# A change to a kernel

A Trainium2 kernel in raw Bass. Each change is traced through the code before it is run; then its result is given, and at the end why.

## The inputs

The reference program's inputs, by name, type and shape:

~~~text
x: float32 [6250, 256]
src: int32 [100000]
dst: int32 [100000]
edge_attr_64: float32 [100000, 64]
L0_gnn_eps: float32 []
L0_gnn_ee_w1: float32 [64, 256]
L0_gnn_ee_b1: float32 [256]
L0_gnn_ee_w2: float32 [256, 256]
L0_gnn_ee_b2: float32 [256]
L0_gnn_w1: float32 [256, 1024]
L0_gnn_b1: float32 [1024]
L0_gnn_g1: float32 [1024]
L0_gnn_be1: float32 [1024]
L0_gnn_w2: float32 [1024, 1024]
L0_gnn_b2: float32 [1024]
L0_gnn_g2: float32 [1024]
L0_gnn_be2: float32 [1024]
L0_gnn_w3: float32 [1024, 256]
L0_gnn_b3: float32 [256]
L0_gnn_bn_g: float32 [256]
L0_gnn_bn_b: float32 [256]
L1_gnn_W: float32 [256, 256]
L1_gnn_b: float32 [256]
L1_gnn_a_src: float32 [1, 8, 32]
L1_gnn_a_trg: float32 [1, 8, 32]
~~~

## The kernel

This version passes the check below. Parts that the changes do not touch are left out, as marked.

~~~python
from contextlib import ExitStack
import concourse.bass as bass
from concourse import mybir
F32, F16, I32, I16 = mybir.dt.float32, mybir.dt.float16, mybir.dt.int32, mybir.dt.int16
BF16 = mybir.dt.bfloat16
ALU = mybir.AluOpType
ACT = mybir.ActivationFunctionType
AX = mybir.AxisListType.X
PE, DVE = mybir.EngineType.PE, mybir.EngineType.DVE
P = 128
N, D, E, ED, H = 6250, 256, 100000, 64, 1024
TN = 125
NT = N // TN
CB = 4
BE = CB * P
RING = 4
NB = -(-E // (BE * RING)) * RING
NBP = NB + RING
NCH = NBP * CB
KH, KD = H // P, D // P
HEADS, HD = 8, 32
TW = D + HEADS
AW = D + 2 * HEADS
LN_EPS = 1e-5
SLOPE = 0.2
GUARD = 1e-10
# ... lines 27 to 32 stand in the diff
    with ExitStack() as ctx:
        keep = Memory(nc, ctx)
        dram = {
            "tab0": nc.dram_tensor("tab0_scratch", (N, 2 * D), F16, kind="Internal").ap(),
            "tab1": nc.dram_tensor("tab1_scratch", (N, TW), F32, kind="Internal").ap(),
            "x1": nc.dram_tensor("x1_scratch", (N, D), F32, kind="Internal").ap(),
            "sched": nc.dram_tensor("sched_scratch", (2, NBP + 4), I32, kind="Internal").ap(),
            "spans": nc.dram_tensor("spans_scratch", (NBP + 4, 2), I32, kind="Internal").ap(),
        }
        sb = {"cols_in": keep.sem("cols_in")}
        for name, shape, dt in [
            ("acc", [P, NT, 2 * D], F32),
            ("ident", [P, P], F32), ("iota16", [P, TN], F16),
            ("negbase", [P, NT], F32), ("nodeid", [P, NT], F32),
            ("st", [P, NT, 2 * HEADS], F32),
            ("lneps", [P, 1], F32), ("rstd0", [P, NT], F32), ("nmr0", [P, NT], F32),
            ("srcs", [P, NCH], I32),
        ]:
            sb[name] = keep.sb(name, shape, dt)
# ... lines 52 to 62 stand in the diff
            nodes(nc, t, dram, sb, stale)
        maxima, selfmax, ctrg, x1_tail = edges1(nc, t, dram, sb, keep)
        finish(nc, t, dram, sb, maxima, selfmax, ctrg, x1_tail, out)
class Memory:
    def __init__(self, nc, ctx):
        self.nc, self.ctx, self.sems = nc, ctx, []
    def sb(self, name, shape, dt):
        return self.ctx.enter_context(self.nc.sbuf_tensor(name, shape, dt))
    def ps(self, name, shape, dt=F32):
        return self.ctx.enter_context(self.nc.psum_tensor(name, shape, dt))
    def sem(self, name):
        self.sems.append(self.ctx.enter_context(self.nc.semaphore(name)))
        return self.sems[-1]
def prepare(nc, t, dram, sb):
    with ExitStack() as ctx:
        m = Memory(nc, ctx)
# ... lines 79 to 91 stand in the diff
        ebh = m.sb("ebh", [ED + 2, D], F16)
        stat = m.sb("stat", [TN, NT, 6], F32)
        mv = m.sb("mv", [TN, NT, 2], F32)
        ht = m.sb("ht", [TN, 2, PG, D], F32)
        tb = m.sb("tb", [TN, 2, PG, 2 * D], F16)
        half = NBP // 2
        drow = m.sb("drow", [half, 2, BE], I32)
        ext = m.sb("ext", [half, 4], F32)
        cmp_ = m.sb("cmp_", [half, 4, NT - 1], F32)
        tile = m.sb("tile", [half, 4], F32)
        sched_sb = m.sb("sched_sb", [half, 2, 2], I32)
        spans_sb = m.sb("spans_sb", [half, 2, 2], I32)
        ld_x = [m.sem(f"ld_x{c}") for c in range(CH)]
        ld_small, ld_dst, cols_in = m.sem("ld_small"), m.sem("ld_dst"), sb["cols_in"]
        iotas = m.sem("iotas")
        consts = m.sem("consts")
        eb_split, ewb_done = m.sem("eb_split"), m.sem("ewb_done")
        var_ready, sd_ready, coef_ready = m.sem("var_ready"), m.sem("sd_ready"), m.sem("coef_ready")
        norm_ready, t_ready, hi_ready = m.sem("norm_ready"), m.sem("t_ready"), m.sem("hi_ready")
        tb_ready, t_free = m.sem("tb_ready"), m.sem("t_free")
# ... lines 112 to 117 stand in the diff
        def tiles(c):
            return slice(c * PG, (c + 1) * PG)
        block = ctx.enter_context(nc.Block())
        @block.sync
        def _(sp):
            sp.dma_start(drow[:], t["dst_flat"].rearrange("(p j e) -> p j e", p=half, j=2)).then_inc(ld_dst, 16)
# ... lines 124 to 130 stand in the diff
            sp.dma_start(dram["spans"][0:1], spans_sb[0:1, 0, :]).then_inc(stored, 16)
            for p in range(2):
                line = dram["sched"][p]
                sp.dma_start(line[1:NBP + 1].rearrange("(p j) -> p j", j=2), sched_sb[:, p, :]).then_inc(stored, 16)
                sp.dma_start(line[0:1].unsqueeze(0), sched_sb[0:1, p, 0:1]).then_inc(stored, 16)
            for c in range(CH):
# ... lines 137 to 143 stand in the diff
        def _(pool):
            pool.iota(icol[:], [[1, P]], base=0, channel_multiplier=0).then_inc(iotas, 1)
            pool.iota(idiag[:], [[1, P]], base=0, channel_multiplier=-1).then_inc(iotas, 1)
            pool.iota(ineg[:], [[-TN, NT]], base=0, channel_multiplier=0).then_inc(iotas, 1)
            pool.iota(inode[:], [[TN, NT]], base=0, channel_multiplier=1).then_inc(iotas, 1)
# ... lines 149 to 165 stand in the diff
            act.dma_start(ebr[ED:ED + 2, :], t["L0_gnn_ee_b1"].partition_broadcast(2)).then_inc(ld_small, 16)
            act.dma_start(eps1[:], t["L0_gnn_eps"].partition_broadcast(P)).then_inc(ld_small, 16)
            def deviation(c):
                act.wait_ge(var_ready, c + 1)
                act.activation(rstd[0:TN, tiles(c)], mv[:, tiles(c), 1], ACT.Sqrt, bias=sb["lneps"][0:TN, :]).then_inc(sd_ready, 1)
            def normalised(c):
                act.wait_ge(coef_ready, c + 1)
                for k in range(c * PG, (c + 1) * PG):
                    h = acc[0:TN, k, 0:D]
                    ins = act.activation(h, h, ACT.Relu, bias=nmr[0:TN, k:k + 1], scale=rstd[0:TN, k:k + 1])
                ins.then_inc(norm_ready, 1)
            def high(c):
                act.wait_ge(t_ready, c + 1)
                if c >= 2:
                    act.wait_ge(tb_stored[c % 2], 32 * (c // 2))
                act.activation(tb[:, c % 2, :, 0:D], ht[:, c % 2], ACT.Copy).then_inc(hi_ready, 1)
# ... lines 182 to 191 left out
            act.dma_start(sb["ewb"][ED:ED + 1, :], ebh[ED:ED + 1, :]).then_inc(ewb_done, 16)
            act.wait_ge(ewb_done, 16)
        @block.vector
        def _(dve):
            def settled(ins):
                ins.then_inc(dve_chain, 1)
                dve.wait_ge(dve_chain, 1)
                dve.sem_inc(dve_chain, -1)
# ... lines 200 to 215 left out
            def coefficients(c):
                dve.wait_ge(sd_ready, c + 1)
                settled(dve.reciprocal(rstd[0:TN, tiles(c)], rstd[0:TN, tiles(c)]))
                dve.scalar_tensor_tensor(out=nmr[0:TN, tiles(c)], in0=mv[:, tiles(c), 0], scalar=-1.0, in1=rstd[0:TN, tiles(c)],
                                         op0=ALU.mult, op1=ALU.mult).then_inc(coef_ready, 1)
# ... lines 221 to 224 left out
            def low(c):
                dve.wait_ge(hi_ready, c + 1)
                settled(dve.tensor_tensor(tb[:, c % 2, :, D:2 * D], ht[:, c % 2], tb[:, c % 2, :, 0:D], ALU.subtract))
                dve.sem_inc(tb_ready, 1)
                dve.sem_inc(t_free, 1)
# ... lines 230 to 233 left out
            dve.wait_ge(ld_small, 16 * 6)
            settled(dve.tensor_scalar(eps1[:], eps1[:], 1.0, None, ALU.add))
            settled(dve.tensor_copy(sb["ewa"][:], er[:]))
            settled(dve.tensor_copy(ebh[:], ebr[:]))
            settled(dve.tensor_tensor(sb["ewb"][:], ebr[:], ebh[:], ALU.subtract))
# ... lines 239 to 245 left out
            settled(dve.tensor_scalar(sched_sb[:, 1, :], tile[:, 2:4], 1.0, None, ALU.add))
            dve.tensor_copy(spans_sb[:], sched_sb[:].rearrange("p c j -> p j c")).then_inc(sched_ready, 1)
            for c in range(CH + 2):
                if c >= 2:
                    low(c - 2)
                if 1 <= c < CH:
                    own(c - 1)
                if c + 1 < CH:
                    stats(c + 1)
                    coefficients(c + 1)
            own(CH - 1)
    return range(m.sems[0].num, m.sems[-1].num + 1)
def one_hot16(dve, out, iota_ps, dsts, negbase, b, tile):
    at = dsts[:, bass.ds(CB * (b + 1), CB)].unsqueeze(2).broadcast_to([P, CB, TN])
    return dve.scalar_tensor_tensor(out=out, in0=at, scalar=negbase[:, bass.ds(tile, 1)],
                                    in1=iota_ps.unsqueeze(1).broadcast_to([P, CB, TN]),
                                    op0=ALU.add, op1=ALU.is_equal)
def tiles_of(nc, engine, table, b, n):
    why = "the schedule counts the tile bounds that a dst has passed: 0 to NT - 1, and one more for ends"
    both = []
    for part, least in ((0, 0), (1, 1)):
        _, v = nc.values_load_multi_w_load_instructions(
            table[0:1, part, bass.ds(b + 1, n)], engines=[engine], min_val=least, max_val=NT - 1 + part,
            skip_runtime_bounds_check_because=why)
        both.append(v)
    return list(zip(*both))
def edges0(nc, t, dram, sb):
    with ExitStack() as ctx:
        m = Memory(nc, ctx)
# ... lines 275 to 282 stand in the diff
        eab = m.sb("eab", [P, 2, BE], F16)
        eah = m.sb("eah", [ED + 2, 2, BE], F16)
        rh = m.sb("rh", [P, 2, CB, D], F16)
        rl = m.sb("rl", [P, 2, CB, D], F16)
        hot = m.sb("hot", [P, 3, CB, TN], F16)
        w = sb["w"]
        centred = m.sb("centred", [P, H], F32)
# ... lines 290 to 295 stand in the diff
        sum_ps = m.ps("sum_ps", [TN, 3, 2 * D])
        iota_ps = m.ps("e_iota_ps", [P, TN])[:]
        ld_tab = m.sem("ld_tab")
        rows_ready = [m.sem(f"rows_ready{s}") for s in range(DEEP)]
        ea_ready = [m.sem(f"ea_ready{s}") for s in range(2)]
        ea_free = m.sem("ea_free")
        ones_ready = m.sem("ones_ready")
        ea_high = m.sem("ea_high")
        ea_split = m.sem("ea_split")
        mlp_done = m.sem("mlp_done")
# ... lines 306 to 308 left out
        rows_free = m.sem("rows_free")
        x_chain = m.sem("x_chain")
        hot_ready = m.sem("hot_ready")
        sum_done = m.sem("sum_done")
        xhot_ready = m.sem("xhot_ready")
        xsum_done = m.sem("xsum_done")
        chain_sem = m.sem("e_chain")
# ... lines 316 to 325 stand in the diff
        def _(sp):
            sp.dma_start(table[:, :, 0:NBP + 1], dram["sched"][:, 0:NBP + 1].unsqueeze(0)).then_inc(ld_tab, 16)
            def load(b, s):
                eb = t["edge_t"][bass.ds(b, 1)].rearrange("a d e -> (a d) e")
                sp.dma_start(ea[0:ED, s, :], eb).then_inc(ea_ready[s], 16)
                sp.dma_start(ea[ED:P, s, :], eb).then_inc(ea_ready[s], 16)
            def turn(i):
                for u in range(RING):
                    sp.wait_ge(ea_free, 1)
                    sp.sem_inc(ea_free, -1)
                    load(RING * i + u + 1, (u + 1) % 2)
            def load_row(r):
                sp.dma_start(whole(r), t["w_rows"][bass.ds(r, 1)].rearrange("a p n -> (a p) n")).then_inc(w_loaded, 16)
            load(0, 0)
            sp.sem_inc(ea_free, 1)
# ... lines 341 to 367 stand in the diff
                act.wait_ge(ea_ready[s], 32)
                act.sem_inc(ea_ready[s], -32)
                act.activation(eab[:, s, :], ea[:, s, :], ACT.Copy).then_inc(ea_high, 1)
                act.activation(eah[0:ED, s, :], ea[0:ED, s, :], ACT.Copy).then_inc(ea_high, 1)
# ... lines 372 to 379 stand in the diff
                act.activation(half(r, 0), centred[:], ACT.Copy).then_inc(w_high, 1)
            def turn():
                for u in range(RING):
                    s = u % 2
                    high_parts(1 - s)
                    act.wait_ge(mlp_done, 1)
                    act.sem_inc(mlp_done, -1)
                    act.wait_ge(r_free, 1)
# ... lines 388 to 398 stand in the diff
        @block.tensor
        def _(pe):
            def edge_mlp(s):
                pe.wait_ge(ea_split, 1)
                pe.sem_inc(ea_split, -1)
                pe.sem_inc(ea_free, 1)
                for k in range(CB):
                    e = slice(k * P, (k + 1) * P)
# ... lines 407 to 417 stand in the diff
            pe.wait_ge(ld_tab, 16)
# ... lines 419 to 446 stand in the diff
                dve.wait_ge(ea_high, 2)
                dve.sem_inc(ea_high, -2)
                dve.tensor_tensor(eab[ED:P, s, :], ea[ED:P, s, :], eab[ED:P, s, :], ALU.subtract).then_inc(ea_split, 1)
            def add(s, lo):
                dve.wait_ge(chain_sem, 1)
                dve.sem_inc(chain_sem, -1)
                dve.wait_ge(sum_done, 1)
                dve.sem_inc(sum_done, -1)
                a = acc[0:TN, bass.ds(lo, 1), :].rearrange("p a c -> p (a c)")
                dve.tensor_tensor(a, a, sum_ps[:, s, :], ALU.add).then_inc(chain_sem, 1)
            def used():
                dve.sem_inc(r_free, 1)
                dve.sem_inc(rows_free, 1)
            def extra_hot(b, x):
                one_hot16(dve, hot[:, 2], iota_ps, dsts, negbase, b, x).then_inc(xhot_ready, 1)
            def add_extra(x):
                dve.wait_ge(xsum_done, 1)
                dve.sem_inc(xsum_done, -1)
                ax = acc[0:TN, bass.ds(x, 1), :].rearrange("p a c -> p (a c)")
                dve.tensor_tensor(ax, ax, sum_ps[:, 2, :], ALU.add).then_inc(x_chain, 1)
                dve.wait_ge(x_chain, 1)
                dve.sem_inc(x_chain, -1)
            def main_hot(b, s, lo):
                one_hot16(dve, hot[:, s], iota_ps, dsts, negbase, b, lo).then_inc(hot_ready, 1)
            def low_activations(s):
                dve.wait_ge(r_high, 1)
                dve.sem_inc(r_high, -1)
                dve.scalar_tensor_tensor(out=rl[:, s].rearrange("p k d -> p (k d)"), in0=mlp_ps[:, s].rearrange("p k d -> p (k d)"),
                                         scalar=0.0, in1=rh[:, s].rearrange("p k d -> p (k d)"),
                                         op0=ALU.max, op1=ALU.subtract).then_inc(r_split, 1)
# ... lines 477 to 497 left out
            dve.memset(wmean[:, KD + KH:WROWS], 0.0).then_inc(w_chain, 1)
            dve.wait_ge(w_chain, 1)
            dve.sem_inc(w_chain, -1)
# ... lines 501 to 504 left out
            def turn(i):
                tiles = tiles_of(nc, DVE, table, RING * i - 1, RING + 2)
                for u in range(RING):
                    b, s = RING * i + u, u % 2
                    if u or not isinstance(i, int):
                        advance(b, s, *tiles[u], tiles[u + 2][0])
                    else:
                        low_parts(1 - s)
                        low_activations(s)
                        main_hot(b + 1, 1 - s, tiles[u + 2][0])
            def row_mean(r):
                dve.wait_ge(w_loaded, 16)
                dve.sem_inc(w_loaded, -16)
                dve.tensor_reduce(wsum[:], whole(r), AX, ALU.add).then_inc(w_chain, 1)
                dve.wait_ge(w_chain, 1)
# ... lines 520 to 525 stand in the diff
                dve.tensor_tensor(half(r, 1), centred[:], half(r, 0), ALU.subtract).then_inc(w_split, 1)
            turn(0)
            for _ in range(4):
# ... lines 529 to 535 stand in the diff
            add((NB - 1) % 2, lo)
            with dve.If(end > lo + 1):
                with dve.Fori(lo + 1, end) as x:
                    extra_hot(NB - 1, x)
                    add_extra(x)
            dve.wait_ge(w_split, 1)
def nodes(nc, t, dram, sb, stale):
    with ExitStack() as ctx:
        m = Memory(nc, ctx)
        acc, ident, lneps, rstd0, nmr0 = sb["acc"], sb["ident"], sb["lneps"], sb["rstd0"], sb["nmr0"]
# ... lines 546 to 552 left out
        cols = {n: pack[:, j * KH:(j + 1) * KH] for j, n in enumerate(("b1", "g1", "be1", "b2", "g2", "be2"))}
        acol = pack[:, 6 * KH:6 * KH + 2 * KD].rearrange("p (c k) -> p c k", k=KD)
        bcol, eb1 = (pack[:, 6 * KH + q * KD:6 * KH + (q + 1) * KD] for q in (2, 3))
        csum = m.sb("csum", [P, 2], F32)
        bpack = m.sb("bpack", [TN, 3 * D + AW], F32)
        bc = {n: bpack[:, j * D:(j + 1) * D] for j, n in enumerate(("b3", "bn_g", "bn_b"))}
        baug = bpack[:, 3 * D:]
        ur = m.sb("ur", [TN, 2, 2 * D], F32)
        rt = m.sb("rt", [P, KD, TN], F32)
        hh = m.sb("hh", [P, KD, TN], F16)
        hl = m.sb("hl", [P, KD, TN], F16)
        z = [m.sb(f"z{j}", [P, KH, TN], F32) for j in (1, 2)]
        a = [m.sb(f"a{j}", [P, KH, TN], F32) for j in (1, 2)]
        room = z[1][:].rearrange("p k n -> p (k n)")
        o1, o2 = KD * D, KD * (D + TN)
        wt = room[:, 0:o1].rearrange("p (k n) -> p k n", n=D)
        bcb = room[:, o1:o2].rearrange("p (k n) -> p k n", n=TN)
        att = room[:, o2:o2 + KD * 2 * HEADS].rearrange("p (k n) -> p k n", n=2 * HEADS)
        ah = [m.sb(f"ah{j}", [P, n, KH, TN], F16) for j, n in ((1, 2), (2, 1))]
        al = [m.sb(f"al{j}", [P, n, KH, TN], F16) for j, n in ((1, 2), (2, 1))]
# ... lines 573 to 592 left out
        def sem(n):
            return m.sem("n_" + n)
# ... lines 595 to 629 left out
        def bodies(eng, body):
            first, last = 4, NT - 2
# ... lines 632 to 642 left out
        def _(sp):
# ... lines 644 to 647 left out
            def body(i, p):
                if has(i, 2):
                    sp.wait_ge(hx_free, 1)
                    sp.sem_inc(hx_free, -1)
                    sp.dma_start(hx[:, p, 1, :], one(x_v, i - 2)).then_inc(hx_ready[p], 16)
                if has(i, 3):
                    sp.wait_ge(x1_ready, 1)
                    sp.sem_inc(x1_ready, -1)
                    sp.dma_start(one(x1_v, i - 3), x1[:]).then_inc(x1_stored, 16)
                if has(i, 4):
                    sp.wait_ge(prow_ready, 1)
                    sp.sem_inc(prow_ready, -1)
                    sp.dma_start(one(tab_v, i - 4), prow[:, 0:TW]).then_inc(prow_stored, 16)
# ... lines 661 to 664 left out
        def _(pool):
            def turnable(i, p):
                pool.tensor_copy(ur[:, p, :], acc[0:TN, bass.ds(i, 1), :].rearrange("p a c -> p (a c)")).then_inc(ur_ready, 1)
# ... lines 668 to 671 left out
            def settled(ins):
                ins.then_inc(pool_chain, 1)
                pool.wait_ge(pool_chain, 1)
                pool.sem_inc(pool_chain, -1)
            def folded(j):
# ... lines 677 to 680 left out
                pool.tensor_tensor(ssq[j], a[j][:, 0, :], a[j][:, 1, :], ALU.add).then_inc(ssq_ready[j], 1)
            def body(i, p):
                if has(i, 0):
                    pool.wait_ge(ur_free, 1)
                    pool.sem_inc(ur_free, -1)
                if has(i, 0, 2):
                    turnable(i + 2, p)
                if has(i, 0):
                    pool.tensor_copy(acc[0:TN, bass.ds(i, 1), 0:TW].rearrange("p a c -> p (a c)"), zero[0:TN, :].broadcast_to([TN, TW]))
                if has(i, 0):
                    folded(0)
                if has(i, 3):
                    pool.wait_ge(o_normed, 1)
                    pool.sem_inc(o_normed, -1)
                    settled(pool.tensor_tensor(o[1 - p], o[1 - p], bc["bn_g"][:], ALU.mult))
                    pool.tensor_tensor(o[1 - p], o[1 - p], bc["bn_b"][:], ALU.add).then_inc(o_scaled, 1)
                if has(i, 2):
                    pool.wait_ge(h0_ready, 1)
                    pool.sem_inc(h0_ready, -1)
                    pool.tensor_tensor(hx[:, p, 0, :], hx[:, p, 0, :], bc["b3"][:], ALU.add).then_inc(hb_ready, 1)
                if has(i, 1):
                    folded(1)
# ... lines 703 to 707 left out
        def _(pe):
            def turn(i, p):
                pe.wait_ge(ur_ready, 1)
                pe.sem_inc(ur_ready, -1)
                for k in range(KD):
                    ins = pe.transpose(t_ps[:, k, :], ur[:, p, D + k * P:D + (k + 1) * P], ident[0:TN, 0:TN])
                ins.then_inc(t_done, 1)
            def products(out, hi, lo, whi, wlo, n, ks=None, rows=False):
                for k in ks or range(n):
                    for q, (x_, w_) in enumerate(((hi, whi), (lo, whi), (hi, wlo))):
                        lhs, rhs = (x_(k), w_(k)) if rows else (w_(k), x_(k))
# ... lines 719 to 755 left out
            def bias_sums():
# ... lines 757 to 759 left out
                pe.matmul(y_ps[:, KH:2 * KH], ones[:], cols["b2"][:], start=True, stop=True).then_inc(csum_done, 1)
# ... lines 761 to 778 left out
            def body(i, p):
# ... lines 780 to 827 left out
                if has(i, 2):
                    output(range(FIRST, KH)).then_inc(y_done, 1)
# ... lines 830 to 833 left out
        def _(act):
            act.dma_start(pack[:], t["cols_pack"]).then_inc(ld_cols, 16)
            act.dma_start(bpack[:, 0:4 * D], t["rows_pack"].partition_broadcast(TN)).then_inc(ld_rows, 16)
# ... lines 837 to 843 left out
            def biased(j, b, half):
                act.wait_ge(z_done[j], 1)
                act.sem_inc(z_done[j], -1)
                for k in range(4 * half, 4 * half + 4):
                    ins = act.activation(z[j][:, k, :], z_ps[j][:, half, (k % 4) * TN:(k % 4 + 1) * TN], ACT.Identity,
                                         bias=cols[b][:, k:k + 1], scale=(1.0, 1.0 / WS)[j])
                if half:
                    ins.then_inc((act_chain, z2_ready)[j], 1)
            def deviation(j):
                act.wait_ge(var_done[j], 1)
                act.sem_inc(var_done[j], -1)
                act.activation(rstd[j][:], v_ps[j], ACT.Sqrt, bias=lneps[:]).then_inc(sd_ready[j], 1)
            def row_deviation(j):
                act.wait_ge(row_var[j], 1)
                act.sem_inc(row_var[j], -1)
                act.activation(rrow[:, j:j + 1], mv3[:, j, 1:2], ACT.Sqrt, bias=lneps[0:TN, :]).then_inc(row_coef[j], 1)
# ... lines 860 to 873 left out
            def high(j, slot):
                act.wait_ge(act_chain, 1)
                act.sem_inc(act_chain, -1)
                act.activation(ah[j][:, slot], a[j][:], ACT.Copy).then_inc(ah_ready[j], 1)
            def high_h():
                act.wait_ge(h_done, 1)
                act.sem_inc(h_done, -1)
                act.activation(hh[:], h_ps, ACT.Copy, scale=1.0 / WS).then_inc(hh_ready, 1)
# ... lines 882 to 884 left out
            def body(i, p):
                if has(i, 0, 1):
                    turned(i + 1)
                if has(i, 0):
                    biased(0, "b1", 0)
                if has(i, 2):
                    deviation(1)
                if has(i, 0):
                    biased(0, "b1", 1)
                if has(i, 3):
                    row_deviation(0)
                if has(i, 0):
                    squares()
                if has(i, 4):
                    act.wait_ge(g_done, 1)
                    act.sem_inc(g_done, -1)
                    act.activation(h2t[:], g_ps, ACT.Relu).then_inc(h2t_ready, 1)
                if has(i, 2):
                    activated(1, "g2", "be2")
                    high(1, 0)
                if has(i, 0):
                    deviation(0)
                if has(i, 1):
                    biased(1, "b2", 0)
                if has(i, 2):
                    act.wait_ge(hx_ready[p], 16)
                    act.sem_inc(hx_ready[p], -16)
                    act.activation(hx[:, p, 0, :], hx[:, p, 1, :], ACT.Relu, bias=sb["nmr0"][0:TN, bass.ds(i - 2, 1)],
                                   scale=sb["rstd0"][0:TN, bass.ds(i - 2, 1)]).then_inc(h0_ready, 1)
                if has(i, 3):
                    row_deviation(1)
                if has(i, 1):
                    biased(1, "b2", 1)
                if has(i, 0):
                    activated(0, "g1", "be1", high_h if has(i, 0, 1) else None)
                    high(0, p)
            bodies(act, body)
        @block.vector
        def _(dve):
            def settled(ins):
                ins.then_inc(chain_sem, 1)
                dve.wait_ge(chain_sem, 1)
                dve.sem_inc(chain_sem, -1)
            dve.memset(ones[:], 1.0 / H).then_inc(ones_ready, 1)
# ... lines 929 to 960 left out
            def squares():
                dve.wait_ge(z2_ready, 1)
                dve.sem_inc(z2_ready, -1)
                dve.tensor_tensor(a[1][:], z[1][:], z[1][:], ALU.mult).then_inc(sq_ready[1], 1)
# ... lines 965 to 969 left out
            def inverse(j, read=None):
# ... lines 971 to 974 left out
                dve.reciprocal(rstd[j][:], rstd[j][:]).then_inc(rstd_ready, 1)
            def scaled(j):
                dve.wait_ge(rstd_ready, 1)
                dve.sem_inc(rstd_ready, -1)
                dve.tensor_tensor(z[j][:], z[j][:], rstd[j][:].unsqueeze(1).broadcast_to([P, KH, TN]), ALU.mult).then_inc(zn_ready[j], 1)
            def low(j, slot):
                dve.wait_ge(ah_ready[j], 1)
                dve.sem_inc(ah_ready[j], -1)
                dve.tensor_tensor(al[j][:, slot], a[j][:], ah[j][:, slot], ALU.subtract).then_inc(a_split[j], 1)
# ... lines 984 to 988 left out
            def low_h():
                dve.wait_ge(hh_ready, 1)
                dve.sem_inc(hh_ready, -1)
                dve.scalar_tensor_tensor(out=hl[:], in0=h_ps, scalar=1.0 / WS, in1=hh[:],
                                         op0=ALU.mult, op1=ALU.subtract).then_inc(h_split, 1)
            low_h()
            score_parts()
            def body(i, p):
# ... lines 997 to 1013 left out
                if has(i, 3):
                    dve.bn_aggr(mv3[:, 0, :], st3[:, 0, :]).then_inc(row_var[0], 1)
# ... lines 1016 to 1038 left out
                if has(i, 3):
                    chain_done()
                    dve.bn_aggr(mv3[:, 1, :], st3[:, 1, :]).then_inc(row_var[1], 1)
# ... lines 1042 to 1057 left out
                if has(i, 4):
# ... lines 1059 to 1061 left out
                    dve.tensor_copy(sb["st"][0:TN, bass.ds(i - 4, 1), :].rearrange("p a c -> p (a c)"), prow[:, D:AW]).then_inc(st_kept, 1)
# ... lines 1063 to 1065 left out
def split3(dve, chain_sem, x, parts, rest):
# ... lines 1067 to 1069 left out
    dve.tensor_tensor(rest, x, parts[0], ALU.subtract).then_inc(chain_sem, 1)
# ... lines 1071 to 1075 left out
    dve.tensor_tensor(parts[2], rest, parts[1], ALU.subtract).then_inc(chain_sem, 1)
# ... lines 1077 to 1087 left out
def edges1(nc, t, dram, sb, keep):
# ... lines 1089 to 1092 left out
    with ExitStack() as ctx:
        m = Memory(nc, ctx)
        acc, iota16, negbase, nodeid, ident, st = (
            sb["acc"], sb["iota16"], sb["negbase"], sb["nodeid"], sb["ident"], sb["st"])
        KT = TN + 1
        TC = 2 * HEADS
        PAIR = RING // 2
        DEEP = 2 * RING
        srcs = sb["srcs"]
        dsts = m.sb("a_dsts", [P, NCH + CB], F32)
        table = m.sb("table1", [1, NBP + 4, 2], I32)
# ... lines 1104 to 1111 left out
        rows = m.sb("a_rows", [P, DEEP, CB, TW], F32)
# ... lines 1113 to 1125 left out
        sum_ps = [m.ps(f"sum{s}_ps", [TN, TW]) for s in range(3)]
# ... lines 1127 to 1135 left out
        rows_ready = [m.sem(f"a_rows_ready{s}") for s in range(DEEP)]
        rows_in = m.sem("a_rows_in")
        rows_free = m.sem("a_rows_free")
# ... lines 1139 to 1145 left out
        sum_done = m.sem("a_sum_done")
        xhot_ready = m.sem("a_xhot_ready")
        xsum_done = m.sem("a_xsum_done")
        max_read = m.sem("max_read")
        lines = m.sem("a_lines")
# ... lines 1151 to 1162 left out
        def await_(eng, sem, i, u, k=0, n=1):
# ... lines 1164 to 1172 left out
        def _(sp):
            dst_rows = t["dst_flat"].rearrange("(b r e) -> b (r e)", r=PAIR, e=BE)
            def load(pair, h):
                sp.dma_start(dstb[:, h * PAIR:(h + 1) * PAIR, :].rearrange("p r e -> p (r e)"),
                             dst_rows[bass.ds(pair, 1)].broadcast_to([P, PAIR * BE])).then_inc(dstb_ready[h], 16)
# ... lines 1178 to 1216 left out
        def _(act):
# ... lines 1218 to 1221 left out
            def scaled(tile, heads):
                for h in heads:
                    f = slice(h * HD, (h + 1) * HD)
                    ins = act.activation(hs[:, f], hs[:, f], ACT.Copy,
                                         scale=pself[:, bass.ds(tile, 1), h:h + 1].rearrange("p a c -> p (a c)"))
# ... lines 1227 to 1240 left out
            def body(i, u):
                s = u % 2
                if has(i, u, 1):
                    await_(act, d_ready, i, u)
                    exponents(1 - s, (u + 1) % RING)
                if u:
                    if u == 1:
                        loaded()
                    scaled(i, range(HEADS)[3 * (u - 1):3 * u])
            rounds(act, body)
        @block.tensor
        def _(pe):
            def targets(out, h, tile, first):
                for k in range(CB):
                    lhs = hot_t[0:KT, h, k * P:(k + 1) * P]
# ... lines 1256 to 1265 left out
            def sums(out, h, row):
                for k in range(CB):
                    ins = pe.matmul(out[:], hot[:, h, k, :], feat[:, row, k, :], start=(k == 0), stop=(k == CB - 1))
                return ins
# ... lines 1270 to 1289 left out
            early = spans_of(nc, PE, table, 0, 3)
# ... lines 1291 to 1296 left out
            def body_of(spans):
                def body(i, u):
                    s = u % 2
                    if has(i, u, -1):
                        other_sums((u - 1) % RING, *spans[u])
                    await_(pe, feat_ready, i, u)
                    sums(sum_ps[s], u, u).then_inc(sum_done, 1)
                    if has(i, u, 3):
                        await_(pe, hot_t_ready, i, u)
                        await_(pe, ht_free, i, u)
                        prepared(1 - s, (u + 3) % RING, *spans[u + 4])
# ... lines 1308 to 1320 left out
        def _(dve):
            def settled(ins):
                ins.then_inc(chain_sem, 1)
                dve.wait_ge(chain_sem, 1)
                dve.sem_inc(chain_sem, -1)
# ... lines 1326 to 1348 left out
            def add(slot, tile):
# ... lines 1350 to 1356 left out
            def edge_hot(slot, b, tile):
                at = dsts[:, bass.ds(CB * (b + 1), CB)].unsqueeze(2).broadcast_to([P, CB, TN])
# ... lines 1359 to 1382 left out
            early = spans_of(nc, DVE, table, 0, 3)
# ... lines 1384 to 1415 left out
            def body_of(spans, half):
                def body(i, u):
# ... lines 1418 to 1453 left out
                    if has(i, u, -1):
                        lo, end = spans[u]
# ... lines 1456 to 1488 left out
            lo, end = spans_of(nc, DVE, table, NB - 1, 1)[0]
# ... lines 1490 to 1498 left out
def finish(nc, t, dram, sb, maxima, selfmax, ctrg, x1_tail, out):
    with ExitStack() as ctx:
        m = Memory(nc, ctx)
        acc, ident = sb["acc"], sb["ident"]
# ... lines 1503 to 1507 left out
        top = m.sb("top", [P, 1], F32)
        FB = 5
# ... lines 1510 to 1522 left out
        def _(sp):
            out_v = out.rearrange("(t p) c -> p t c", p=TN)
            for i in range(steps):
                tiles = slice(i * FB, (i + 1) * FB)
# ... lines 1527 to 1551 left out
        def _(dve):
            def settled(ins):
                ins.then_inc(chain_sem, 1)
                dve.wait_ge(chain_sem, 1)
                dve.sem_inc(chain_sem, -1)
# ... lines 1557 to 1575 left out
            for i in range(steps):
                tiles = slice(i * FB, (i + 1) * FB)
# ... lines 1578 to 1589 left out
def kernel(**inputs):
# ... lines 1591 to 1597 left out
    rows = [np.asarray(inputs[f"L0_gnn_w{k}"]).reshape(-1, P, H) for k in (1, 2)]
# ... lines 1599 to 1615 left out
~~~

## The check

Each version is built for the chip and then run in the instruction-level simulator with its race detector on. The run must end, and the outputs must be finite and agree with the reference within bounds. A version can fail by a data race, a semaphore race, a deadlock, NaN or inf, wrong values, a read of memory that it has not written, or a refusal by the build. The simulator fills memory that was never written with NaN and refuses most reads of bytes that still belong to an earlier tile.

## Change 1, to the kernel above

~~~diff
--- before.py
+++ after.py
@@ -27,6 +27,9 @@
 WS = 64.0
 PG = 5
 WROWS = KD + KH + KH * D // H
+RAW_AT = 3
+def early(r):
+    return RING + NB // RING // WROWS * RING * r + RAW_AT
 FAR = -1.0e30
 CAP = 87.0
 def build(nc, t, out):
@@ -52,11 +55,12 @@
         with ExitStack() as first:
             layer0 = Memory(nc, first)
             for name, shape, dt in [
-                ("w", [P, WROWS, 2, H], F16),
+                ("w", [P, WROWS + 1, 2, H], F16),
             ]:
                 sb[name] = layer0.sb(name, shape, dt)
             with ExitStack() as edge_mlp:
-                for name, shape, dt in [("ewa", [P, D], F16), ("ewb", [ED + 2, D], F16), ("dsts", [P, NCH + CB], F32)]:
+                for name, shape, dt in [("ewa", [P, D], F16), ("ewb", [ED + 2, D], F16), ("dsts", [P, NCH + CB], F32),
+                                        ("b2bc", [P, D], F32)]:
                     sb[name] = Memory(nc, edge_mlp).sb(name, shape, dt)
                 stale = prepare(nc, t, dram, sb)
                 edges0(nc, t, dram, sb)
@@ -79,13 +83,14 @@
         acc, rstd, nmr = sb["acc"], sb["rstd0"], sb["nmr0"]
         CH = NT // PG
         HALF = 112
+        AHEAD, BESIDE = 14, 2
         icol = m.sb("icol", [P, P], I32)
         idiag = m.sb("idiag", [P, P], I32)
         ineg = m.sb("ineg", [P, NT], I32)
         inode = m.sb("inode", [P, NT], I32)
         ithr = m.sb("ithr", [P, NT - 1], I32)
         thr = m.sb("thr", [P, NT - 1], F32)
-        b2bc = m.sb("p_b2bc", [TN, D], F32)
+        b2bc = sb["b2bc"]
         eps1 = m.sb("eps1", [P, 1], F32)
         er = m.sb("er", [P, D], F32)
         ebr = m.sb("ebr", [ED + 2, D], F32)
@@ -112,6 +117,7 @@
         tb_stored = [m.sem(f"tb_stored{s}") for s in range(2)]
         dve_chain = m.sem("p_dve_chain")
         sched_ready, stored = m.sem("sched_ready"), m.sem("p_stored")
+        srcs_in, raw_in = m.sem("srcs_in"), m.sem("raw_in")
         x_v = t["x"].rearrange("(t p) c -> p t c", p=TN)
         tb_v = dram["tab0"].rearrange("(t p) c -> p t c", p=TN)
         splits = (slice(0, HALF), slice(HALF, TN))
@@ -124,7 +130,8 @@
             for c in range(CH):
                 for rows in splits:
                     sp.dma_start(acc[rows, tiles(c), 0:D], x_v[rows, tiles(c), :]).then_inc(ld_x[c], 16)
-            sp.dma_start(sb["srcs"][:], t["src_cols"]).then_inc(stored, 16)
+                if c == 0:
+                    sp.dma_start(sb["srcs"][:], t["src_cols"]).then_inc(srcs_in, 16)
             sp.wait_ge(sched_ready, 1)
             sp.sem_inc(sched_ready, -1)
             sp.dma_start(dram["spans"][1:NBP + 1].rearrange("(p j) c -> p (j c)", j=2), spans_sb[:].rearrange("p j c -> p (j c)")).then_inc(stored, 16)
@@ -137,7 +144,7 @@
                 sp.wait_ge(tb_ready, c + 1)
                 for rows in splits:
                     sp.dma_start(tb_v[rows, tiles(c), :], tb[rows, c % 2]).then_inc(tb_stored[c % 2], 16)
-            sp.wait_ge(stored, 112)
+            sp.wait_ge(stored, 96)
             for s in range(2):
                 sp.wait_ge(tb_stored[s], 32 * (CH // 2))
         @block.gpsimd
@@ -149,17 +156,29 @@
             pool.iota(ithr[:], [[TN, NT - 1]], base=TN, channel_multiplier=0).then_inc(iotas, 1)
             pool.dma_start(sb["dsts"][:], t["dst_cols"]).then_inc(cols_in, 16)
             pool.memset(acc[:, 0:NT // 2, D:2 * D], 0.0)
+            def raw_rows(first, n):
+                for q in range(first, min(first + n, CB * WROWS)):
+                    r, k = divmod(q, CB)
+                    room = sb["w"][:, r + 1].rearrange("p q n -> p (q n)").bitcast(F32)
+                    at = CB * early(r) + k
+                    pool.indirect_dma_start(room[:, k * D:(k + 1) * D], None, t["x"],
+                                            bass.IndirectOffsetOnAxis(ap=sb["srcs"][:, at:at + 1], axis=0)).then_inc(raw_in, 16)
+            pool.wait_ge(srcs_in, 16)
+            raw_rows(0, AHEAD)
             pool.wait_ge(ld_small, 16 * 6)
             for c in range(CH):
+                raw_rows(AHEAD + BESIDE * c, BESIDE)
                 pool.wait_ge(norm_ready, c + 1)
                 if c >= 2:
                     pool.wait_ge(t_free, c - 1)
-                pool.tensor_tensor(ht[:, c % 2], acc[0:TN, tiles(c), 0:D], b2bc[:].unsqueeze(1).broadcast_to([TN, PG, D]),
+                pool.tensor_tensor(ht[:, c % 2], acc[0:TN, tiles(c), 0:D], b2bc[0:TN, :].unsqueeze(1).broadcast_to([TN, PG, D]),
                                    ALU.add).then_inc(t_ready, 1)
+            raw_rows(AHEAD + BESIDE * CH, CB * WROWS)
             pool.wait_ge(cols_in, 16)
+            pool.wait_ge(raw_in, 16 * CB * WROWS)
         @block.scalar
         def _(act):
-            act.dma_start(b2bc[:], t["L0_gnn_ee_b2"].partition_broadcast(TN)).then_inc(ld_small, 16)
+            act.dma_start(b2bc[:], t["L0_gnn_ee_b2"].partition_broadcast(P)).then_inc(ld_small, 16)
             act.dma_start(er[0:ED, :], t["L0_gnn_ee_w1"]).then_inc(ld_small, 16)
             act.dma_start(er[ED:2 * ED, :], t["L0_gnn_ee_w1"]).then_inc(ld_small, 16)
             act.dma_start(ebr[0:ED, :], t["L0_gnn_ee_w1"]).then_inc(ld_small, 16)
@@ -275,8 +294,10 @@
         acc, iota16, negbase, ewa, ewb = sb["acc"], sb["iota16"], sb["negbase"], sb["ewa"], sb["ewb"]
         srcs = sb["srcs"]
         dsts = sb["dsts"]
-        DEEP = 6
-        FULL, REST = divmod(NB, DEEP)
+        DEEP = 5
+        TURN = NB // RING // WROWS * RING
+        assert NB == RING + TURN * WROWS and (TURN - 1) % DEEP == 0
+        rows_at = [b for b in range(NB) if b < RING or (b - RING) % TURN != RAW_AT]
         table = sb["st"][0:1].rearrange("p t c -> p (t c)")[:, 0:2 * (NBP + 4)].bitcast(I32).rearrange("p (c n) -> p c n", c=2)
         rows = m.sb("rows", [P, DEEP, CB, 2 * D], F16)
         ea = m.sb("ea", [P, 2, BE], F32)
@@ -290,6 +311,10 @@
         wsum = m.sb("wsum", [P, 1], F32)
         wneg = m.sb("wneg", [P, 1], F32)
         wmean = m.sb("wmean", [P, WROWS], F32)
+        xst = m.sb("xst", [P, CB, 6], F32)
+        xmv = m.sb("xmv", [P, CB, 2], F32)
+        xr = m.sb("xr", [P, CB], F32)
+        xn = m.sb("xn", [P, CB], F32)
         TURNS = (NB // RING - 1) // WROWS
         assert 1 + WROWS * TURNS == NB // RING
         mlp_ps = m.ps("mlp_ps", [P, 2, CB, D])
@@ -316,10 +341,15 @@
         w_loaded, w_taken = m.sem("w_loaded"), m.sem("w_taken")
         wneg_ready, w_centred, w_high, w_split = m.sem("wneg_ready"), m.sem("w_centred"), m.sem("w_high"), m.sem("w_split")
         w_chain = m.sem("w_chain")
+        xvar_ready, xsd_ready, xcoef_ready = m.sem("xvar_ready"), m.sem("xsd_ready"), m.sem("xcoef_ready")
+        xrelu_ready, xb_ready, xhigh_ready = m.sem("xrelu_ready"), m.sem("xb_ready"), m.sem("xhigh_ready")
+        raw_split, raw_used = m.sem("raw_split"), m.sem("raw_used")
         def whole(r):
             return w[:, bass.ds(r, 1)].rearrange("p a q n -> p (a q n)").bitcast(F32)
         def half(r, q):
             return w[:, bass.ds(r, 1), q, :].rearrange("p a n -> p (a n)")
+        def raw(r, k):
+            return whole(r)[:, k * D:(k + 1) * D]
         lines = m.sem("e_lines")
         block = ctx.enter_context(nc.Block())
         @block.sync
@@ -341,27 +371,28 @@
             load_row(0)
             turn(0)
             with sp.Fori(0, WROWS - 1) as r:
-                with sp.Fori(0, TURNS // 2) as k:
+                with sp.Fori(0, TURNS - 1) as k:
                     turn(TURNS * r + k + 1)
                 sp.wait_ge(w_taken, 1)
                 sp.sem_inc(w_taken, -1)
+                sp.wait_ge(raw_used, 1)
+                sp.sem_inc(raw_used, -1)
                 load_row(r + 1)
-                with sp.Fori(TURNS // 2, TURNS) as k:
-                    turn(TURNS * r + k + 1)
+                turn(TURNS * r + TURNS)
             with sp.Fori(NB // RING - TURNS, NB // RING) as i:
                 turn(i)
         @block.gpsimd
         def _(pool):
             pool.memset(eah[ED:ED + 2, :, :], 1.0).then_inc(ones_ready, 1)
-            for b in range(NB):
-                if b >= DEEP:
-                    pool.wait_ge(rows_free, b - DEEP + 1)
+            for n, b in enumerate(rows_at):
+                if n >= DEEP:
+                    pool.wait_ge(rows_free, rows_at[n - DEEP] + 1)
                 for k in range(CB):
                     c = CB * b + k
                     pool.indirect_dma_start(
-                        rows[:, b % DEEP, k, :], None, dram["tab0"],
+                        rows[:, n % DEEP, k, :], None, dram["tab0"],
                         bass.IndirectOffsetOnAxis(ap=srcs[:, c:c + 1], axis=0),
-                    ).then_inc(rows_ready[b % DEEP], 16)
+                    ).then_inc(rows_ready[n % DEEP], 16)
         @block.scalar
         def _(act):
             def high_parts(s):
@@ -372,8 +403,6 @@
             def row(r):
                 act.wait_ge(wneg_ready, 1)
                 act.sem_inc(wneg_ready, -1)
-                act.wait_ge(w_split, 1)
-                act.sem_inc(w_split, -1)
                 act.activation(centred[:], whole(r), ACT.Identity, bias=wneg[:], scale=WS).then_inc(w_centred, 1)
                 act.wait_ge(w_centred, 1)
                 act.sem_inc(w_centred, -1)
@@ -388,11 +417,26 @@
                     act.sem_inc(r_free, -1)
                     act.activation(rh[:, s].rearrange("p k d -> p (k d)"), mlp_ps[:, s].rearrange("p k d -> p (k d)"),
                                    ACT.Relu).then_inc(r_high, 1)
+            def raw_high(r):
+                act.wait_ge(xvar_ready, 1)
+                act.sem_inc(xvar_ready, -1)
+                act.activation(xr[:], xmv[:, :, 1], ACT.Sqrt, bias=sb["lneps"][:]).then_inc(xsd_ready, 1)
+                act.wait_ge(w_split, 1)
+                act.sem_inc(w_split, -1)
+                act.wait_ge(xcoef_ready, 1)
+                act.sem_inc(xcoef_ready, -1)
+                for k in range(CB):
+                    ins = act.activation(centred[:, k * D:(k + 1) * D], raw(r, k), ACT.Relu, bias=xn[:, k:k + 1], scale=xr[:, k:k + 1])
+                ins.then_inc(xrelu_ready, 1)
+                act.wait_ge(xb_ready, 1)
+                act.sem_inc(xb_ready, -1)
+                act.activation(half(r, 0), centred[:], ACT.Copy).then_inc(xhigh_ready, 1)
             act.sem_inc(r_free, 2)
             act.sem_inc(w_split, 1)
             high_parts(0)
             turn()
             with act.Fori(0, WROWS) as r:
+                raw_high(r + 1)
                 with act.Fori(0, TURNS):
                     turn()
                 row(r)
@@ -407,11 +451,11 @@
                     pe.matmul(mlp_ps[:, s, k, :], eab[:, s, e], ewa[:], start=True, stop=False)
                     ins = pe.matmul(mlp_ps[:, s, k, :], eah[:, s, e], ewb[:], start=False, stop=True)
                 ins.then_inc(mlp_done, 1)
-            def sums(out, h, ring, s):
+            def sums(out, h, high, low, s):
                 for k in range(CB):
                     lhs = hot[:, h, k, :]
-                    pe.matmul(out[:, 0:D], lhs, rows[:, ring, k, 0:D], start=(k == 0), stop=False, skip_group_check=True)
-                    pe.matmul(out[:, 0:D], lhs, rows[:, ring, k, D:2 * D], start=False, stop=False, skip_group_check=True)
+                    pe.matmul(out[:, 0:D], lhs, high(k), start=(k == 0), stop=False, skip_group_check=True)
+                    pe.matmul(out[:, 0:D], lhs, low(k), start=False, stop=False, skip_group_check=True)
                     pe.matmul(out[:, D:2 * D], lhs, rh[:, s, k, :], start=False, stop=False, skip_group_check=True)
                     ins = pe.matmul(out[:, D:2 * D], lhs, rl[:, s, k, :], start=False, stop=(k == CB - 1), skip_group_check=True)
                 return ins
@@ -419,28 +463,46 @@
             pe.wait_ge(ones_ready, 1)
             pe.sem_inc(ones_ready, -1)
             edge_mlp(0)
-            def body(tiles, i, u):
+            def gathered(ring):
+                return lambda k: rows[:, ring, k, 0:D], lambda k: rows[:, ring, k, D:2 * D]
+            def resident(r):
+                return lambda k: half(r, 0)[:, k * D:(k + 1) * D], lambda k: half(r, 1)[:, k * D:(k + 1) * D]
+            def body(span, u, high, low, landed):
                 s = u % 2
                 edge_mlp(1 - s)
-                lo, end = tiles[u]
+                lo, end = span
                 pe.wait_ge(hot_ready, 1)
                 pe.sem_inc(hot_ready, -1)
                 pe.wait_ge(r_split, 1)
                 pe.sem_inc(r_split, -1)
-                pe.wait_ge(rows_ready[u], 16 * CB * (i + 1))
-                sums(sum_ps[:, s, :], s, u, s).then_inc(sum_done, 1)
+                landed()
+                sums(sum_ps[:, s, :], s, high, low, s).then_inc(sum_done, 1)
                 with pe.If(end > lo + 1):
                     with pe.Fori(lo + 1, end):
                         pe.wait_ge(xhot_ready, 1)
                         pe.sem_inc(xhot_ready, -1)
-                        sums(sum_ps[:, 2, :], 2, u, s).then_inc(xsum_done, 1)
-            with pe.Fori(0, FULL) as i:
-                tiles = tiles_of(nc, PE, table, DEEP * i, DEEP)
-                for u in range(DEEP):
-                    body(tiles, i, u)
-            tiles = tiles_of(nc, PE, table, DEEP * FULL, REST)
-            for u in range(REST):
-                body(tiles, FULL, u)
+                        sums(sum_ps[:, 2, :], 2, high, low, s).then_inc(xsum_done, 1)
+            def from_ring(span, u, n, turn=None):
+                ring, full = n % DEEP, n // DEEP + 1
+                if turn is not None:
+                    full = (TURN - 1) // DEEP * turn + full
+                body(span, u, *gathered(ring), lambda: pe.wait_ge(rows_ready[ring], 16 * CB * full))
+            def from_room(span, u, r):
+                def landed():
+                    pe.wait_ge(raw_split, 1)
+                    pe.sem_inc(raw_split, -1)
+                body(span, u, *resident(r), landed)
+            tiles = tiles_of(nc, PE, table, 0, RING)
+            for u in range(RING):
+                from_ring(tiles[u], u, u)
+            with pe.Fori(0, WROWS) as r:
+                for j in range(TURN):
+                    if j % RING == 0:
+                        tiles = tiles_of(nc, PE, table, TURN * r + (RING + j), RING)
+                    if j == RAW_AT:
+                        from_room(tiles[j % RING], j, r + 1)
+                    else:
+                        from_ring(tiles[j % RING], j, RING + j - (j > RAW_AT), r)
         @block.vector
         def _(dve):
             def low_parts(s):
@@ -520,6 +582,28 @@
                 dve.sem_inc(w_chain, -1)
                 dve.sem_inc(w_taken, 1)
                 dve.tensor_tensor(wneg[:], wsum[:], wmean[:, bass.ds(r, 1)], ALU.mult).then_inc(wneg_ready, 1)
+            def settled(ins):
+                ins.then_inc(w_chain, 1)
+                dve.wait_ge(w_chain, 1)
+                dve.sem_inc(w_chain, -1)
+            def raw_low(r):
+                for k in range(CB):
+                    ins = dve.bn_stats(xst[:, k, :], raw(r, k))
+                settled(ins)
+                for k in range(CB):
+                    ins = dve.bn_aggr(xmv[:, k, :], xst[:, k, :])
+                ins.then_inc(xvar_ready, 1)
+                dve.wait_ge(xsd_ready, 1)
+                dve.sem_inc(xsd_ready, -1)
+                settled(dve.reciprocal(xr[:], xr[:]))
+                dve.scalar_tensor_tensor(out=xn[:], in0=xmv[:, :, 0], scalar=-1.0, in1=xr[:], op0=ALU.mult, op1=ALU.mult).then_inc(xcoef_ready, 1)
+                dve.wait_ge(xrelu_ready, 1)
+                dve.sem_inc(xrelu_ready, -1)
+                h = centred[:].rearrange("p (k d) -> p k d", k=CB)
+                dve.tensor_tensor(h, h, sb["b2bc"][:].unsqueeze(1).broadcast_to([P, CB, D]), ALU.add).then_inc(xb_ready, 1)
+                dve.wait_ge(xhigh_ready, 1)
+                dve.sem_inc(xhigh_ready, -1)
+                dve.tensor_tensor(half(r, 1), centred[:], half(r, 0), ALU.subtract).then_inc(raw_split, 1)
             def row_low(r):
                 dve.wait_ge(w_high, 1)
                 dve.sem_inc(w_high, -1)
@@ -529,7 +613,11 @@
                 dve.sem_inc(lines, 1)
             with dve.Fori(0, WROWS) as r:
                 row_mean(r)
-                with dve.Fori(0, TURNS) as k:
+                raw_low(r + 1)
+                with dve.Fori(0, TURNS // 2) as k:
+                    turn(TURNS * r + k + 1)
+                dve.sem_inc(raw_used, 1)
+                with dve.Fori(TURNS // 2, TURNS) as k:
                     turn(TURNS * r + k + 1)
                 row_low(r)
             lo, end = tiles_of(nc, DVE, table, NB - 1, 1)[0]
~~~

### Trace

1. Hunks in order.
 - `RAW_AT`, `early(r)`: new index helpers.
 - `w` grows from `WROWS` to `WROWS + 1` rows. `b2bc` moves from `prepare` to the scope around `prepare` and `edges0`, now on P partitions.
 - `prepare`: `srcs` loads after the first x chunk on `srcs_in`, `stored` wait 112 becomes 96, and Pool gathers raw x rows into `w[:, r+1]` on `raw_in`.
 - `edges0`: `DEEP` 6 to 5, `rows_at`, tiles `xst`, `xmv`, `xr`, `xn`, and eight semaphores.
 - SP: `load_row` comes after three turns and a `raw_used` wait. Pool: the ring skips resident batches.
 - Act: `raw_high`, with the `w_split` wait moved there. PE: `from_ring` and `from_room`. DVE: `raw_low` and the `raw_used` increment.

2. Constants. `NB` = 49*4 = 196, `NBP` = 200, `NCH` = 800, `WROWS` = 2+8+2 = 12, `TURNS` = 4. `TURN` = 49//12*4 = 16. The assert needs 196 = 4+16*12, true, and 15 % 5 = 0, true. `early(r)` = 7+16r gives 7, 23, ..., 183, and `rows_at` drops exactly those batches. Indices agree.

3. Are all raw rows fetched before use? `raw_rows(0, 14)`, ten calls of 2 reaching 34, then the remainder to `CB * WROWS` = 48. The closing wait is 16*48 = 768, the full count of every gather, so the shared semaphore does no harm. `srcs` is complete after `pool.wait_ge(srcs_in, 16)`. Remaining `stored` DMAs: two for spans and four for sched, so 6*16 = 96. Closed.

4. `b2bc` on 128 partitions: the load is `partition_broadcast(P)`, and Pool reads `b2bc[0:TN, :]` after `ld_small` reaches 96. DVE in `edges0` reads all 128 after that block. Bytes are written under that name. Closed.

5. Ring slots on Pool and PE. Pool position n uses slot n % 5. First PE batches: n = 0..3, wait 64. In block r, j = 0 gives n = 4, slot 4, full = 1+3r. j = 3 is resident. j = 4 gives n = 7, slot 2, full = 2+3r. j = 15 gives n = 18, slot 3, full = 4+3r. Each block adds 15 fills, 3 per slot, matching `(TURN - 1) // DEEP * turn`. Pool reuses a slot after `rows_free` reaches `rows_at[n - DEEP] + 1`; `used()` counts resident batches too, so the threshold is in batch numbers as needed. Closed.

6. Does `raw_low`/`raw_high` hold its order? `bn_stats` is settled before `bn_aggr`; `xvar_ready` releases the Sqrt; `xsd_ready` releases a settled reciprocal; `xcoef_ready` releases the four Relus. These read `raw(r, k)` into `centred`. DVE adds `b2bc`, `xb_ready` releases the Copy into `half(r, 0)`, and `xhigh_ready` releases the subtraction into `half(r, 1)`. Both overwrites of the raw fp32 bytes follow all reads. The two halves hold 1024 columns each, and `resident` slices k*D in both. The value is Relu of the normalised row plus b2, the same formula as `tab0`. Operands are SBUF, with [P, 1] scale and bias. Closed.

7. `centred` is shared with `row(r)`, whose `w_split` wait was removed. Could `row(r)` overwrite it while DVE still subtracts in `raw_low(r + 1)`? PE waits `raw_split` before the sums of batch 16r+7; DVE adds those after `sum_done` and `used()` gives `r_free`. Act consumes four turns of `r_free`, up to batch 16r+19, before `row(r)`. The chain orders the write. In the other direction, `raw_high` waits `w_split` from `row_low(r - 1)`; the first is covered by `act.sem_inc(w_split, 1)`. Twelve are consumed of thirteen, leaving one for the final DVE wait. Closed.

8. Room reuse by `load_row(r + 1)`. DVE increments `raw_used` after turns 4r+1 and 4r+2, hence after batch 16r+8, where the sums of 16r+7 are collected; the body of `advance` is left out. SP waits after turn 4r+3. Row 12 is never loaded with weights, as r ends at 10. `w_taken` and `raw_used` each get 12 increments and 11 decrements. Closed on the printed lines.

9. Deadlock? At block r, Act waits in `raw_high` for DVE, which has finished turn 4r. That turn needs only Act's own turn 4r and PE. `row_mean(r)` needs row r, loaded during block r-1 after a `raw_used` that does not depend on that load. PE stops at batch 16r+7 for `raw_split`, which needs only DVE and Act. No cycle. How `stale` semaphores are cleared is left out.

10. Space in `edges0`, bytes per partition.
 - Keep: acc 102400, ident 512, iota16 250, negbase and nodeid 400, st 3200, lneps 4, rstd0 and nmr0 400, srcs 3200. Sum 110366.
 - `w`: 13*2*1024*2 = 53248, giving 163614.
 - ewa 512, ewb 512, dsts 804*4 = 3216, b2bc 1024, giving 168878.
 - rows 5*4*512*2 = 20480, ea 4096, eab 2048, eah 2048, rh 4096, rl 4096, hot 3000, centred 4096: 43960.
 - wsum 4, wneg 4, wmean 48, xst 96, xmv 32, xr 16, xn 16: 216.
 - Total 168878 + 43960 + 216 = 213054.
 The Trainium skill's SBUF page gives 224 KiB active less 16 KiB for the DMA-descriptor scratch: 229376 - 16384 = 212992. The total exceeds this by 62 bytes.

11. Is a term counted twice or missing? `table` is a view of `st`, so it costs nothing. The tiles of `prepare` are released with its own ExitStack. The ewa, ewb, dsts and b2bc stack is still open during `edges0`. The version before: `w` 4096 less, `rows` 4096 more, no b2bc (1024), no x tiles (160): 213054 - 1184 = 211870, which fits with 1122 to spare. That agrees with the passing kernel. The growth of 1184 is larger than the room of 1122. Padding each tensor could only add. The page writes "≈208 KiB" for the remainder, so a margin of 62 bytes leaves some doubt.

12. Space in `prepare`: 168878 plus about 31400, near 200300. It fits, so `edges0` is where allocation would stop.

13. Weighing. Ordering, counts, ring arithmetic and values all close. The riskiest new access, the weight load over a resident room, is closed by `sp.wait_ge(raw_used, 1)`. The one fault found is the allocation of `edges0` at 213054 bytes against 212992, met at build time before anything runs. The forecast is a refusal for lack of space, with doubt only over the exact limit.

Verdict before the run: the build refuses it (chance of passing: 32 in 100).

### Result

The version was refused by the build.

~~~text
AssertionError: ran out of SBUF while allocating tensor centred (dt.float32[128, 1024]); need 4096B, have 3944B (base=225400, top=229344)
  line 1701, in kernel: build(nc, t, out)
  line 66, in build: edges0(nc, t, dram, sb)
  line 310, in edges0: centred = m.sb("centred", [P, H], F32)
  line 74, in sb: return self.ctx.enter_context(self.nc.sbuf_tensor(name, shape, dt))
~~~

## Trying a fix

Steps 10 and 11 found this: `centred` needs 4096 bytes and has 3944, 225400 to 229344. `b2bc` and the x tiles outgrow `edges0`. Bytes of `st` past `table` can hold `b2bc`. The longer `w` likely squeezes `nodes` too; its spare row can hold `ur`.

~~~diff
--- before.py
+++ after.py
@@ -60,7 +60,7 @@
                 sb[name] = layer0.sb(name, shape, dt)
             with ExitStack() as edge_mlp:
-                for name, shape, dt in [("ewa", [P, D], F16), ("ewb", [ED + 2, D], F16), ("dsts", [P, NCH + CB], F32),
-                                        ("b2bc", [P, D], F32)]:
+                for name, shape, dt in [("ewa", [P, D], F16), ("ewb", [ED + 2, D], F16), ("dsts", [P, NCH + CB], F32)]:
                     sb[name] = Memory(nc, edge_mlp).sb(name, shape, dt)
+                sb["b2bc"] = sb["st"][:].rearrange("p t c -> p (t c)")[:, 2 * (NBP + 4):2 * (NBP + 4) + D]
                 stale = prepare(nc, t, dram, sb)
                 edges0(nc, t, dram, sb)
@@ -646,5 +646,5 @@
         bc = {n: bpack[:, j * D:(j + 1) * D] for j, n in enumerate(("b3", "bn_g", "bn_b"))}
         baug = bpack[:, 3 * D:]
-        ur = m.sb("ur", [TN, 2, 2 * D], F32)
+        ur = sb["w"][0:TN, WROWS].rearrange("p q n -> p (q n)").bitcast(F32).rearrange("p (s c) -> p s c", s=2)
         rt = m.sb("rt", [P, KD, TN], F32)
         hh = m.sb("hh", [P, KD, TN], F16)
~~~

After `centred` and the 216 bytes of small tiles the base would be 229712 plus padding, 368 over 229344; moving `b2bc` frees 1024. `table` takes columns 0 to 407 of the 800 in `st`, `b2bc` 408 to 663. `ur` needs 4096 bytes, exactly row 12 of `w`, idle after `edges0`. The risks are a left-out write to `st` in `prepare`, and faults hidden behind the refusal; the printed orders hold, so passing is likelier. Chance of passing: 77 in 100.

The patched version failed with a semaphore race.

~~~text
SemaphoreRace: Pool (I-18403) drains, which waits for semaphore $131 a_rows_ready7 to reach 2304, the software DGE's count for the DMAs it queued on it, but the semaphore is at 1536 after being decremented or cleared without a dma_reset: on hardware Pool is still waiting (dma_reset the semaphore before clearing it).
~~~

### A second try, on top of the first

The first try's fault is gone: the build passes, and a second fault it hid shows. `a_rows_ready7` belongs to `edges1`. Its slot takes 24 of the 196 batches, four DMAs of 16 each: 1536. The surplus, 2304 - 1536 = 768, is 16 * 48, every gather on `raw_in`. Number 131 was therefore likely `raw_in`, which the change made last in the range returned as `stale`; that range is likely cleared in `nodes`. A clear leaves the software DGE's count at 768, so Pool's drain wants both sums. The repair must keep a Pool DMA semaphore out of that range, as `cols_in` already is through `keep`. The six alternating handshakes of `raw_low` also shrink to two semaphores, so that later blocks reuse fewer old numbers.

~~~diff
--- before.py
+++ after.py
@@ -43,5 +43,5 @@
             "spans": nc.dram_tensor("spans_scratch", (NBP + 4, 2), I32, kind="Internal").ap(),
         }
-        sb = {"cols_in": keep.sem("cols_in")}
+        sb = {"cols_in": keep.sem("cols_in"), "raw_in": keep.sem("raw_in")}
         for name, shape, dt in [
             ("acc", [P, NT, 2 * D], F32),
@@ -118,5 +118,5 @@
         dve_chain = m.sem("p_dve_chain")
         sched_ready, stored = m.sem("sched_ready"), m.sem("p_stored")
-        srcs_in, raw_in = m.sem("srcs_in"), m.sem("raw_in")
+        srcs_in, raw_in = m.sem("srcs_in"), sb["raw_in"]
         x_v = t["x"].rearrange("(t p) c -> p t c", p=TN)
         tb_v = dram["tab0"].rearrange("(t p) c -> p t c", p=TN)
@@ -342,6 +342,6 @@
         wneg_ready, w_centred, w_high, w_split = m.sem("wneg_ready"), m.sem("w_centred"), m.sem("w_high"), m.sem("w_split")
         w_chain = m.sem("w_chain")
-        xvar_ready, xsd_ready, xcoef_ready = m.sem("xvar_ready"), m.sem("xsd_ready"), m.sem("xcoef_ready")
-        xrelu_ready, xb_ready, xhigh_ready = m.sem("xrelu_ready"), m.sem("xb_ready"), m.sem("xhigh_ready")
+        xvar_ready = xcoef_ready = xb_ready = m.sem("x_dve")
+        xsd_ready = xrelu_ready = xhigh_ready = m.sem("x_act")
         raw_split, raw_used = m.sem("raw_split"), m.sem("raw_used")
         def whole(r):
~~~

`raw_in` stays at 768, is never cleared and its number is never handed out again, so `a_rows_ready7` should drain at 1536. In each merged handshake the next increment follows the other engine's wait and decrement, so no wait can take a wrong one. The run was already in `edges1` without a complaint about values. Open risks are numbers reused by `finish` and the final comparison. Chance of passing: 80 in 100.

The patched version passed the check.

The run confirms that both faults are gone in the simulator; the patched version was not run on a chip. The patch cures both: `b2bc` asks for no space of its own, and `raw_in` no longer lies in the `stale` range. Raw gathering and resident rooms stay. That `nodes` needed `ur` moved, and that `nodes` clears `stale`, were guesses at left-out lines. That number 131 had been `raw_in` was inferred from the surplus of 768; no message prints it. Merging six semaphores into two was not tested alone, and it too can shift the numbers that later blocks get. Keeping `raw_in` out of the range was not the only repair, as "must" says: the message names another, a `dma_reset` before the clear.

## Why change 1 failed

SBUF is given out whole at build time, so each tensor counts while its scope is open. Before the change `b2bc` closed with `prepare`; without it `centred` fitted with 872 B over, or 816 B after `wsum`, `wneg` and `wmean`, unpadded. The extra row of `w` and the smaller `DEEP` cancel at 4096 B; the kept 1024 B decides. The x tiles (160 B) were never reached.

The second rule comes from the second message: a semaphore on which Pool queued DMAs keeps the software DGE's count, and clearing its value without a `dma_reset` does not lower that count. A later owner of the number starts from the old sum. `prepare` had kept its printed Pool DMA on `cols_in`, which belongs to `keep` and lies outside the returned range.

On a chip. The build refuses this version, so no program exists and nothing reaches a chip.

The trace in hindsight. The forecast of a refusal was right, and step 10 decided it. Its "exceeds this by 62 bytes" is false: the shortfall is 152 B at `centred`, and 368 B with the 216 B that follow, unpadded. Its tile sums recount correctly, but the base stands 274 B above 16384 + 208742, and the top is 229344, not 229376. Step 11, "fits with 1122 to spare", is false: at most 816 B. By the trace's figures `centred` would have fitted and `xmv` failed.

The second message adds what step 3 missed. Its wait is complete and sharing one semaphore among the gathers does no harm, but the software DGE's count outlives the semaphore, so "Closed" came too early. Step 13, "Ordering, counts, ring arithmetic and values all close", is false for the same reason. Step 9 named the gap, the left-out clearing of `stale`, without asking which queue had used each semaphore. Step 8 rested partly on the left-out `advance`; the patched version passed with that order unchanged.

To carry over. When a buffer is moved to a longer-lived scope to be read by a second phase, add up that phase's SBUF in bytes, and treat a sum within a few hundred bytes of the limit as undecided until the build has run, since padding and reserved bytes come on top. When a Pool DMA gets a new semaphore, check also whether that semaphore is later lowered or cleared without a `dma_reset` and its number then reused.
